# First-batch attention terms moved to the vector engine, a single drain semaphore for f1, and a per-chunk wait for yT reuse

A Trainium2 kernel in raw Bass, reviewed for correctness before it was run.

## The reference

~~~python
import numpy as np
import jax
import jax.numpy as jnp
def _softmax(x, axis=-1):
    return jax.nn.softmax(x, axis=axis)
def _gelu(x):
    return jax.nn.gelu(x, approximate=True)
def _silu(x):
    return jax.nn.silu(x)
def _sigmoid(x):
    return jax.nn.sigmoid(x)
def _layernorm(x, axis=-1, eps=1e-05):
    m = jnp.mean(x, axis=axis, keepdims=True)
    v = jnp.var(x, axis=axis, keepdims=True)
    return (x - m) / jnp.sqrt(v + eps)
def _scatter_add(tgt, idx, src, axis=0):
    return tgt.at[idx].add(src)
def _segment_sum(src, seg, n):
    return jax.ops.segment_sum(src, seg, n)
kernel_name = 'mk_adj_seq_d1_adj_r2_ac45ef'
def setup_inputs(seed: int=0):
    np.random.seed(seed)
    _w = jnp.asarray
    def _rec_inputs():
        import jax
        import jax.numpy as jnp
        _gk = jax.random.key(seed)
        x = -0.0005207 + 1.001 * jax.random.normal(jax.random.fold_in(_gk, 1), (8, 2048, 128), jnp.float32)
        _w = (1.0 + jnp.arange(2048, dtype=jnp.float32)) ** (-0.5)
        _w = _w / _w.mean()
        _pij = jnp.clip(0.000976562 * _w[:, None] * _w[None, :], 0.0, 1.0)
        _a = jax.random.uniform(jax.random.fold_in(_gk, 2), (8, 2048, 2048)) < _pij
        _a = jnp.logical_or(_a, jnp.eye(2048, dtype=bool))
        _af = _a.astype(jnp.float32)
        _af = _af * jax.random.uniform(jax.random.fold_in(_gk, 3), (8, 2048, 2048), jnp.float32, 0.05, 1)
        adj = _af
        return (x, adj)
    x, adj = _rec_inputs()
    def _L0_gnn_setup():
        import jax, jax.numpy as jnp
        import numpy as np
        ALPHA = 0.2
        key = jax.random.key(seed)
        ks = jax.random.split(key, 6)
        B, N, F_IN, F_OUT = (4, 2048, 128, 128)
        return {'input': jax.random.normal(ks[0], (B, N, F_IN), dtype=jnp.float32), 'adj': jax.random.uniform(ks[1], (B, N, N), dtype=jnp.float32), 'W': jax.random.normal(ks[2], (F_IN, F_OUT), dtype=jnp.float32) * (np.sqrt(2.0) / np.sqrt(F_IN)), 'a1': jax.random.normal(ks[3], (F_OUT, 1), dtype=jnp.float32) * 0.1, 'a2': jax.random.normal(ks[4], (F_OUT, 1), dtype=jnp.float32) * 0.1, 'bias': jax.random.normal(ks[5], (N, F_OUT), dtype=jnp.float32) * 0.02}
    _L0_gnn_all = _L0_gnn_setup()
    _L0_gnn_in = {k: v for k, v in _L0_gnn_all.items() if k in ('W', 'a1', 'a2', 'bias')}
    del _L0_gnn_all
    return {'x': x, 'adj': adj, 'L0_gnn_W': _L0_gnn_in['W'], 'L0_gnn_a1': _L0_gnn_in['a1'], 'L0_gnn_a2': _L0_gnn_in['a2'], 'L0_gnn_bias': _L0_gnn_in['bias']}
def reference(x, adj, L0_gnn_W, L0_gnn_a1, L0_gnn_a2, L0_gnn_bias):
    import jax
    import jax.numpy as jnp
    def _L0_gnn_ref(input, adj, W, a1, a2, bias):
        import jax, jax.numpy as jnp
        import numpy as np
        ALPHA = 0.2
        h = jnp.einsum('bnf,fo->bno', input, W)
        f1 = h @ a1
        f2 = h @ a2
        e = f1 + jnp.swapaxes(f2, 1, 2)
        e = jnp.where(e >= 0, e, ALPHA * e)
        attention = jax.nn.softmax(adj * e, axis=1)
        h_prime = jnp.einsum('bij,bjo->bio', attention, h) + bias[None, :, :]
        return h_prime + input
    x = _L0_gnn_ref(x, adj, L0_gnn_W, L0_gnn_a1, L0_gnn_a2, L0_gnn_bias)
    return x
_drawn_inputs = setup_inputs
def setup_inputs(seed=0):
    import zlib
    import numpy as np
    out = dict(_drawn_inputs(seed))
    spreads = {}
    factors = {'L0_gnn_a1': 3.197, 'L0_gnn_a2': 2.793, 'L0_gnn_bias': 2.837}
    for name, (base, spread) in spreads.items():
        noise = np.random.default_rng([zlib.crc32(name.encode()), seed]).standard_normal(out[name].shape)
        drawn = base * np.exp(spread * noise) if base else spread * noise
        out[name] = jnp.asarray(drawn.astype(out[name].dtype))
    for name, factor in factors.items():
        out[name] = (out[name] * factor).astype(out[name].dtype)
    return out
~~~

## The kernel before

This version passed the check below.

~~~python
from contextlib import ExitStack
import concourse.bass as bass
from concourse import mybir
ALU = mybir.AluOpType
ACT = mybir.ActivationFunctionType
AX_X = mybir.AxisListType.X
F32 = mybir.dt.float32
F32R = mybir.dt.float32r
P = 128
CHUNK = 512
SLOPE = 0.2
NEG_BIG = -3.4028234663852886e38
AT_BANKS = 3
BLOCK_BUFS = 4
UNIT_COLS = 256
UNIT_BUFS = 4
def gat_kernel(
    nc: bass.Bass,
    x: bass.AP,
    adj: bass.AP,
    W: bass.AP,
    a1: bass.AP,
    a2: bass.AP,
    bias: bass.AP,
    out: bass.AP,
):
    B, N, F = x.shape
    O = W.shape[1]
    assert F == P and O == P and N % CHUNK == 0
    BLOCKS = N // P
    CHUNKS = N // CHUNK
    PER_CHUNK = CHUNK // P
    AT_PER_BATCH = BLOCKS * CHUNKS
    UNITS = N // UNIT_COLS
    PER_UNIT = UNIT_COLS // P
    assert UNITS % UNIT_BUFS == 0 and BLOCKS % BLOCK_BUFS == 0
    at_bank = [i % AT_BANKS for i in range(AT_PER_BATCH)]
    def chunk_before(i):
        j = i - 1
        while at_bank[j % AT_PER_BATCH] != at_bank[i]:
            j -= 1
        return j
    O_PIECES = [(1 + q // 2, q % 2, "O", q) for q in range(CHUNKS)]
    F_PIECES = [(10, 1, "F", 0)]
    PER_BODY = len(O_PIECES) + len(F_PIECES)
    SPLIT = 1
    FIRST_SPLIT = CHUNKS - SPLIT
    DOTS = [(kind, q) for q in range(CHUNKS) for kind in range(2)]
    FOLDS = 2
    DOT_STEPS = [0, 1, 2, 3, 4, 5, 6, 7]
    SUM_STEP = 9
    COPY_F2_STEP = 10
    ADD_STEPS = [10, 11, 12, 13]
    assert len(DOTS) == len(DOT_STEPS) and CHUNKS == len(ADD_STEPS)
    assert SUM_STEP < F_PIECES[0][0] and F_PIECES[-1][0] + 2 < BLOCKS
    def pieces(first, last):
        found = ([] if first else O_PIECES) + ([] if last else F_PIECES)
        return sorted(found)
    def side_base(b):
        if isinstance(b, int) and b == 0:
            return 0
        if isinstance(b, int) and b == B:
            return PER_BODY * (b - 1)
        return PER_BODY * b - len(O_PIECES)
    HALVES = [slice(0, BLOCKS // 2), slice(BLOCKS // 2, BLOCKS)]
    adj_units = adj.rearrange("b (t p) (u c) -> b u p t c", p=P, c=UNIT_COLS)
    x_rows = x.rearrange("b (t p) f -> b p t f", p=P)
    out_rows = out.rearrange("b (t p) f -> b p t f", p=P)
    bias_rows = bias.rearrange("(t p) f -> p t f", p=P)
    f1_dram = nc.dram_tensor("f1_dram", [BLOCKS, P], F32).ap()
    with ExitStack() as ctx:
        def sb(name, shape, dtype=F32):
            return ctx.enter_context(nc.sbuf_tensor(name, shape, dtype))
        def psum(name, shape):
            return ctx.enter_context(nc.psum_tensor(name, shape, F32))
        def sem(name):
            return ctx.enter_context(nc.semaphore(name))
        adj_sb = sb("adj_sb", [P, UNIT_BUFS, BLOCKS, UNIT_COLS])
        block = sb("block", [P, BLOCK_BUFS, N])
        f1_all = sb("f1_all", [P, 2, N])
        f1_rows = sb("f1_rows", [BLOCKS, P])
        f_new = sb("f_new", [P, 2, BLOCKS])
        f2_all = sb("f2_all", [P, 2, BLOCKS])
        x_in = sb("x_in", [P, 2, BLOCKS, F])
        products = sb("products", [P, 2, BLOCKS, F])
        bias_sb = sb("bias_sb", [P, BLOCKS, F])
        yT_sb = sb("yT_sb", [P, N])
        out_sb = sb("out_sb", [P, BLOCKS, O])
        xn = sb("xn", [P, 2, F])
        E_hi = sb("E_hi", [P, 2, SPLIT, CHUNK], F32R)
        E_lo = sb("E_lo", [P, 2, SPLIT, CHUNK], F32R)
        xn_hi = sb("xn_hi", [P, 2, F], F32R)
        xn_lo = sb("xn_lo", [P, 2, F], F32R)
        chunk_max = sb("chunk_max", [P, 2, CHUNKS])
        neg_max = sb("neg_max", [P, 2, 1])
        z_sum = sb("z_sum", [P, 2, 1])
        z_inv = sb("z_inv", [P, 2, 1])
        ident = sb("ident", [P, P])
        w_sb = sb("w_sb", [P, O])
        wa_rows = sb("wa_rows", [P, 2, F])
        wT = sb("wT", [P, P])
        a12 = sb("a12", [P, 2])
        yT_ps = psum("yT_ps", [P, CHUNKS, CHUNK])
        at_ps = psum("at_ps", [P, AT_BANKS, CHUNK])
        side_ps = psum("side_ps", [P, CHUNK])
        weights_landed = sem("weights_landed")
        bias_landed = sem("bias_landed")
        x_landed = sem("x_landed")
        x_added = sem("x_added")
        first_f2 = sem("first_f2")
        multiplied = sem("multiplied")
        dots_done = sem("dots_done")
        first_f1 = sem("first_f1")
        f1_stored = sem("f1_stored")
        f1_spread = sem("f1_spread")
        f2_copied = sem("f2_copied")
        adj_landed = [sem(f"adj_landed{i}") for i in range(UNIT_BUFS)]
        zeroed = sem("zeroed")
        ident_ready = sem("ident_ready")
        wT_made = sem("wT_made")
        wT_copied = sem("wT_copied")
        wa_made = sem("wa_made")
        wa_ready = sem("wa_ready")
        adj_transposed = sem("adj_transposed")
        t_done = sem("t_done")
        e_done = sem("e_done")
        s_done = sem("s_done")
        max_done = sem("max_done")
        exp_done = sem("exp_done")
        inv_done = sem("inv_done")
        xn_done = sem("xn_done")
        hi_done = sem("hi_done")
        lo_done = sem("lo_done")
        xn_hi_done = sem("xn_hi_done")
        xn_lo_done = sem("xn_lo_done")
        mm_done = sem("mm_done")
        yT_copied = sem("yT_copied")
        first_made = sem("first_made")
        first_drained = [sem("first_drained_act"), sem("first_drained_dve")]
        side_made = sem("side_made")
        side_drained = sem("side_drained")
        out_stored = sem("out_stored")
        code = ctx.enter_context(nc.Block())
        def batches(eng, body):
            body(0, True, False)
            with eng.Fori(1, B - 1) as b:
                body(b, False, False)
            body(B - 1, False, True)
        def wait(eng, s, value):
            if not isinstance(value, int) or value > 0:
                eng.wait_ge(s, value)
        def parity(b):
            return b % 2
        def first_piece(q):
            return f1_all[:, 0, q * CHUNK:(q + 1) * CHUNK], yT_ps[:, q, :]
        def quarter(q):
            return slice(q * PER_CHUNK, (q + 1) * PER_CHUNK)
        @code.sync
        def _(sp):
            sp.dma_start(w_sb[:], W).then_inc(weights_landed, 16)
            sp.dma_start(a12[:, 0:1], a1).then_inc(weights_landed, 16)
            sp.dma_start(a12[:, 1:2], a2).then_inc(weights_landed, 16)
            for half in HALVES:
                sp.dma_start(x_in[:, 0, half], x_rows[0, :, half]).then_inc(x_landed, 16)
            def load_adj(b, m, wait_for):
                if wait_for is not None:
                    sp.wait_ge(adj_transposed, wait_for)
                sp.dma_start(adj_sb[:, m % UNIT_BUFS], adj_units[b, m]).then_inc(
                    adj_landed[m % UNIT_BUFS], 16)
            def load_x(b, first):
                if first:
                    sp.wait_ge(first_f1, 1)
                    sp.wait_ge(multiplied, 1)
                else:
                    sp.wait_ge(xn_hi_done, BLOCKS * (b - 1))
                for half in HALVES:
                    sp.dma_start(x_in[:, parity(b), half], x_rows[b, :, half]).then_inc(x_landed, 16)
            def store_out(b):
                sp.wait_ge(side_drained, side_base(b + 1) + len(O_PIECES))
                sp.dma_start(out_rows[b], out_sb[:]).then_inc(out_stored, 16)
            def spread_f1(b):
                sp.wait_ge(side_drained, side_base(b))
                sp.dma_start(f1_dram, f1_rows[:]).then_inc(f1_stored, 16)
                sp.wait_ge(f1_stored, 16 * b)
                sp.dma_start(f1_all[:, parity(b), :].rearrange("p (o i) -> p o i", o=1),
                             f1_dram.rearrange("(o t) p -> o (t p)", o=1).partition_broadcast(P)).then_inc(f1_spread, 16)
            per_unit = PER_UNIT * CHUNKS
            def load_batch(b, first, last):
                for m in range(UNITS):
                    count = b * UNITS + m - UNIT_BUFS + 1
                    if not first and m == 6:
                        store_out(b - 1)
                    if not first and m == 1:
                        spread_f1(b)
                    load_adj(b, m, None if first and m < UNIT_BUFS else count * per_unit)
                    if first and m == 1:
                        for half in HALVES:
                            sp.dma_start(bias_sb[:, half], bias_rows[:, half]).then_inc(bias_landed, 16)
                    if not last and m == 2:
                        load_x(b + 1, first)
            batches(sp, load_batch)
            for q in range(CHUNKS):
                sp.wait_ge(side_drained, side_base(B) + q + 1)
                rows = slice(q * PER_CHUNK, (q + 1) * PER_CHUNK)
                sp.dma_start(out_rows[B - 1, :, rows], out_sb[:, rows]).then_inc(out_stored, 16)
            sp.wait_ge(out_stored, 16 * (B - 1 + CHUNKS))
        @code.gpsimd
        def _(pool):
            pool.memset(ident[:], 0.0).then_inc(zeroed, 1)
            pool.wait_ge(zeroed, 1)
            pool.affine_select(out=ident[:], in_=ident[:], compare_op=ALU.not_equal, fill=1.0, base=0,
                               pattern=[[-1, P]], channel_multiplier=1).then_inc(ident_ready, 1)
            def multiply(b, kind, q):
                if (kind, q) == DOTS[0]:
                    pool.wait_ge(x_landed, 32 * (b + 1))
                wa = wa_rows[:, kind:kind + 1, :].broadcast_to([P, PER_CHUNK, F])
                pool.tensor_tensor(products[:, kind, quarter(q), :], x_in[:, parity(b), quarter(q), :], wa,
                                   ALU.mult).then_inc(multiplied, 1)
            def fold(b, i):
                kind, q = DOTS[i]
                width = F
                for step in range(FOLDS):
                    width //= 2
                    low = products[:, kind, quarter(q), 0:width]
                    pool.wait_ge(multiplied, CHUNKS + (len(DOTS) * (b - 1) + i) * (FOLDS + 1) + step + 1)
                    pool.tensor_tensor(low, low, products[:, kind, quarter(q), width:2 * width], ALU.add
                                       ).then_inc(multiplied, 1)
            def copy_f2(b):
                if isinstance(b, int) and b == 0:
                    pool.wait_ge(first_f2, BLOCKS)
                else:
                    pool.wait_ge(dots_done, b)
                pool.tensor_copy(f2_all[:, parity(b), :], f_new[:, 1, :]).then_inc(f2_copied, 1)
            def add_bias(b, q):
                pool.tensor_tensor(out_sb[:, quarter(q), :], x_in[:, parity(b), quarter(q), :],
                                   bias_sb[:, quarter(q), :], ALU.add).then_inc(x_added, 1)
            def split(b, n, k):
                pool.tensor_tensor(xn_hi[:, n % 2, :], x_in[:, parity(b), n, :],
                                   z_inv[:, n % 2, :].broadcast_to([P, F]), ALU.mult).then_inc(xn_hi_done, 1)
                pool.wait_ge(xn_hi_done, k + 1)
                pool.wait_ge(xn_done, k + 1)
                pool.tensor_tensor(xn_lo[:, n % 2, :], xn[:, n % 2, :], xn_hi[:, n % 2, :].bitcast(F32),
                                   ALU.subtract).then_inc(xn_lo_done, 1)
                for i in range(SPLIT):
                    pool.wait_ge(hi_done, SPLIT * k + i + 1)
                    c = FIRST_SPLIT + i
                    pool.tensor_tensor(E_lo[:, n % 2, i, :], block[:, n % BLOCK_BUFS, c * CHUNK:(c + 1) * CHUNK],
                                       E_hi[:, n % 2, i, :].bitcast(F32), ALU.subtract).then_inc(lo_done, 1)
            pool.wait_ge(wa_ready, 2)
            pool.wait_ge(x_landed, 32)
            for q in range(CHUNKS):
                multiply(0, 1, q)
            copy_f2(0)
            pool.wait_ge(bias_landed, 32)
            def body(b, first, last):
                for n in range(BLOCKS):
                    k = BLOCKS * b + n
                    if n == ADD_STEPS[0]:
                        wait(pool, out_stored, 16 * b)
                    pool.wait_ge(inv_done, k + 1)
                    wait(pool, mm_done, CHUNKS * (k - 1))
                    pool.tensor_tensor(xn[:, n % 2, :], x_in[:, parity(b), n, :],
                                       z_inv[:, n % 2, :].broadcast_to([P, F]), ALU.mult).then_inc(xn_done, 1)
                    split(b, n, k)
                    if not last:
                        for i, step in enumerate(DOT_STEPS):
                            if n == step:
                                multiply(b + 1, *DOTS[i])
                                fold(b + 1, i)
                        if n == COPY_F2_STEP:
                            copy_f2(b + 1)
                    if n in ADD_STEPS:
                        add_bias(b, ADD_STEPS.index(n))
            batches(pool, body)
        @code.scalar
        def _(act):
            def take_f1(count):
                act.wait_ge(side_made, count)
                act.copy(f1_rows[:], side_ps[0:BLOCKS, 0:P]).then_inc(side_drained, 1)
            def add_f(b, n, count):
                wait(act, mm_done, CHUNKS * (count - BLOCK_BUFS + 1))
                act.activation(block[:, n % BLOCK_BUFS, :], f1_all[:, parity(b), :], ACT.Identity,
                               bias=f2_all[:, parity(b), n:n + 1], scale=1.0).then_inc(t_done, 1)
            act.wait_ge(wT_made, 1)
            act.copy(wT[:], side_ps[:, 0:P]).then_inc(wT_copied, 1)
            for kind in range(2):
                act.wait_ge(wa_made, kind + 1)
                act.copy(wa_rows[:, kind, :], at_ps[:, kind, 0:F]).then_inc(wa_ready, 1)
            for r in range(BLOCKS):
                act.wait_ge(multiplied, r // PER_CHUNK + 1)
                product = products[:, 1, r, :]
                act.activation(product, product, ACT.Identity, bias=0.0, scale=1.0,
                               accum_out=f_new[:, 1, r:r + 1]).then_inc(first_f2, 1)
            for q in range(0, CHUNKS, 2):
                act.wait_ge(first_made, q + 1)
                act.copy(*first_piece(q)).then_inc(first_drained[0], 1)
            for engine in range(2):
                act.wait_ge(first_drained[engine], CHUNKS // 2)
            act.wait_ge(f2_copied, 1)
            add_f(0, 0, 0)
            add_f(0, 1, 1)
            def body(b, first, last):
                todo = [(step, place, kind, part, i) for i, (step, place, kind, part)
                        in enumerate(pieces(first, last))]
                def side(step, place):
                    for s, p, kind, part, i in todo:
                        if (s, p) == (step, place) and kind == "F":
                            take_f1(side_base(b) + i + 1)
                for n in range(BLOCKS):
                    k = BLOCKS * b + n
                    side(n - 1, 1)
                    if n + 2 < BLOCKS:
                        add_f(b, n + 2, k + 2)
                    elif not last:
                        if n + 2 == BLOCKS:
                            act.wait_ge(f1_spread, 16 * (b + 1))
                            act.wait_ge(f2_copied, b + 2)
                        add_f(b + 1, n + 2 - BLOCKS, k + 2)
                    act.wait_ge(max_done, k + 1)
                    wait(act, inv_done, k - 1)
                    E = block[:, n % BLOCK_BUFS, :]
                    act.activation(E, E, ACT.Exp, bias=neg_max[:, n % 2, :], scale=1.0,
                                   accum_out=z_sum[:, n % 2, :]).then_inc(exp_done, 1)
                    act.wait_ge(exp_done, k + 1)
                    for i in range(SPLIT):
                        c = FIRST_SPLIT + i
                        act.copy(E_hi[:, n % 2, i, :], E[:, c * CHUNK:(c + 1) * CHUNK]).then_inc(hi_done, 1)
                    side(n, 0)
                    if n == 0 and not first:
                        copy_yT(b - 1, CHUNKS)
            def copy_yT(b, chunks):
                for c in range(chunks):
                    act.wait_ge(mm_done, CHUNKS * (BLOCKS * b + BLOCKS - 1) + c + 1)
                    act.copy(yT_sb[:, c * CHUNK:(c + 1) * CHUNK], yT_ps[:, c, :]).then_inc(yT_copied, 1)
            batches(act, body)
            copy_yT(B - 1, CHUNKS // 2)
        @code.vector
        def _(dve):
            def leaky(n, count, cols):
                dve.wait_ge(t_done, count + 1)
                t = block[:, n % BLOCK_BUFS, cols]
                dve.scalar_tensor_tensor(out=t, in0=t, scalar=SLOPE, in1=t, op0=ALU.mult,
                                         op1=ALU.max).then_inc(e_done, 1)
            def add_residual(b, part, count):
                dve.wait_ge(side_made, count)
                dve.wait_ge(x_added, CHUNKS * b + part + 1)
                rows = out_sb[:, quarter(part), :]
                dve.tensor_tensor(rows, side_ps[:].rearrange("p (r o) -> p r o", o=O), rows, ALU.add
                                  ).then_inc(side_drained, 1)
            def sum_dots(b):
                dve.wait_ge(multiplied, CHUNKS + len(DOTS) * (FOLDS + 1) * b)
                if isinstance(b, int) and b == 1:
                    dve.wait_ge(first_made, CHUNKS)
                else:
                    dve.wait_ge(side_made, side_base(b - 1))
                dve.wait_ge(f2_copied, b)
                dve.tensor_reduce(f_new[:], products[:, :, :, 0:F >> FOLDS], AX_X, ALU.add
                                  ).then_inc(dots_done, 1)
            def invert(n, count):
                dve.wait_ge(exp_done, count + 1)
                wait(dve, xn_hi_done, count - 1)
                dve.reciprocal(z_inv[:, n % 2, :], z_sum[:, n % 2, :]).then_inc(inv_done, 1)
            FIRST_COLS, OTHER_COLS = slice(0, CHUNK), slice(CHUNK, N)
            counts = [dve.alloc_register(f"chunk_count{i}") for i in range(2)]
            dve.reg_mov(counts[0], AT_PER_BATCH + 1)
            dve.wait_ge(wa_ready, 1)
            dve.wait_ge(x_landed, 32)
            for r in range(BLOCKS):
                dve.tensor_tensor_reduce(products[:, 0, r, :], x_in[:, 0, r, :], wa_rows[:, 0, :], 1.0, 0.0,
                                         ALU.mult, ALU.add, f_new[:, 0, r:r + 1]).then_inc(first_f1, 1)
            for q in range(1, CHUNKS, 2):
                dve.wait_ge(first_made, q + 1)
                dve.tensor_copy(*first_piece(q)).then_inc(first_drained[1], 1)
            leaky(0, 0, FIRST_COLS)
            leaky(0, 0, OTHER_COLS)
            def body(b, first, last):
                todo = [(step, place, kind, part, i) for i, (step, place, kind, part)
                        in enumerate(pieces(first, last))]
                def side(step, place):
                    for s, p, kind, part, i in todo:
                        if (s, p) == (step, place) and kind == "O":
                            add_residual(b - 1, part, side_base(b) + i + 1)
                static = first or last
                for n in range(BLOCKS):
                    k = BLOCKS * b + n
                    for c in range(CHUNKS):
                        at = n * CHUNKS + c
                        if c < 2:
                            dve.wait_ge(e_done, 2 * k + c + 1)
                        if static:
                            dve.wait_ge(adj_transposed, CHUNKS * k + c + 1)
                        else:
                            dve.wait_ge(adj_transposed, counts[at % 2])
                            dve.reg_add(counts[(at + 1) % 2], counts[at % 2], 1)
                        chunk = block[:, n % BLOCK_BUFS, c * CHUNK:(c + 1) * CHUNK]
                        dve.tensor_tensor_reduce(chunk, at_ps[:, at_bank[at], :], chunk, 1.0, NEG_BIG,
                                                 ALU.mult, ALU.max, chunk_max[:, n % 2, c:c + 1]
                                                 ).then_inc(s_done, 1)
                        if c == 0 and not (first and n == 0):
                            invert((n - 1) % BLOCKS, k - 1)
                    side(n - 1, 1)
                    if n == SUM_STEP and not last:
                        sum_dots(b + 1)
                    more = not (last and n == BLOCKS - 1)
                    if more:
                        leaky((n + 1) % BLOCKS, k + 1, FIRST_COLS)
                    dve.wait_ge(s_done, CHUNKS * (k + 1))
                    wait(dve, exp_done, k - 1)
                    dve.tensor_reduce(neg_max[:, n % 2, :], chunk_max[:, n % 2, :], AX_X, ALU.max,
                                      negate=True).then_inc(max_done, 1)
                    if more:
                        leaky((n + 1) % BLOCKS, k + 1, OTHER_COLS)
                    side(n, 0)
            batches(dve, body)
            invert(BLOCKS - 1, B * BLOCKS - 1)
            for c in range(CHUNKS // 2, CHUNKS):
                dve.wait_ge(mm_done, CHUNKS * (BLOCKS * B - 1) + c + 1)
                dve.tensor_copy(yT_sb[:, c * CHUNK:(c + 1) * CHUNK], yT_ps[:, c, :]).then_inc(yT_copied, 1)
            for q in range(CHUNKS):
                add_residual(B - 1, q, side_base(B) + q + 1)
        @code.tensor
        def _(pe):
            def transpose_chunk(b, n, c):
                m, half = n // PER_UNIT, n % PER_UNIT
                at = n * CHUNKS + c
                if c == 0 and half == 0:
                    pe.wait_ge(adj_landed[m % UNIT_BUFS], 16 * (UNITS // UNIT_BUFS * b + m // UNIT_BUFS + 1))
                wait(pe, s_done, AT_PER_BATCH * b + chunk_before(at) + 1)
                for r in range(PER_CHUNK):
                    last = pe.transpose(at_ps[:, at_bank[at], r * P:(r + 1) * P],
                                        adj_sb[:, m % UNIT_BUFS, c * PER_CHUNK + r, half * P:(half + 1) * P],
                                        ident[:])
                last.then_inc(adj_transposed, 1)
            def multiply_chunk(b, n, c):
                count = BLOCKS * b + n
                if c == 0:
                    pe.wait_ge(xn_done, count + 1)
                if n == 0:
                    wait(pe, yT_copied, CHUNKS * b)
                if c < FIRST_SPLIT:
                    pe.matmul(yT_ps[:, c, :], xn[:, n % 2, :], block[:, n % BLOCK_BUFS, c * CHUNK:(c + 1) * CHUNK],
                              start=(n == 0), stop=(n == BLOCKS - 1)).then_inc(mm_done, 1)
                    return
                i = c - FIRST_SPLIT
                pe.wait_ge(xn_hi_done, count + 1)
                pe.wait_ge(hi_done, SPLIT * count + i + 1)
                pe.matmul(yT_ps[:, c, :], xn_hi[:, n % 2, :], E_hi[:, n % 2, i, :], start=(n == 0), stop=False)
                pe.wait_ge(xn_lo_done, count + 1)
                pe.matmul(yT_ps[:, c, :], xn_lo[:, n % 2, :], E_hi[:, n % 2, i, :], start=False, stop=False)
                pe.wait_ge(lo_done, SPLIT * count + i + 1)
                pe.matmul(yT_ps[:, c, :], xn_hi[:, n % 2, :], E_lo[:, n % 2, i, :], start=False,
                          stop=(n == BLOCKS - 1)).then_inc(mm_done, 1)
            def side_piece(b, kind, part, count):
                wait(pe, side_drained, count - 1)
                if kind == "F":
                    pe.wait_ge(dots_done, b)
                    pe.transpose(side_ps[0:BLOCKS, 0:P], f_new[:, 0, :], ident[:]).then_inc(side_made, 1)
                else:
                    if part == 0:
                        pe.wait_ge(yT_copied, CHUNKS * (b + 1))
                    for i in range(PER_CHUNK):
                        r = part * PER_CHUNK + i
                        last = pe.matmul(side_ps[:, i * P:(i + 1) * P], yT_sb[:, r * P:(r + 1) * P], w_sb[:],
                                         start=True, stop=True)
                    last.then_inc(side_made, 1)
            pe.wait_ge(ident_ready, 1)
            pe.wait_ge(weights_landed, 48)
            pe.transpose(side_ps[:, 0:P], w_sb[:], ident[:]).then_inc(wT_made, 1)
            pe.wait_ge(wT_copied, 1)
            for kind in range(2):
                pe.matmul(at_ps[:, kind, 0:F], a12[:, kind:kind + 1].broadcast_to([P, P]), wT[:],
                          start=True, stop=True).then_inc(wa_made, 1)
            for q in range(CHUNKS):
                pe.wait_ge(first_f1, PER_CHUNK * (q + 1))
                for i in range(PER_CHUNK):
                    r = q * PER_CHUNK + i
                    last = pe.transpose(yT_ps[:, q, i * P:(i + 1) * P], f_new[:, 0, r:r + 1].broadcast_to([P, P]),
                                        ident[:])
                last.then_inc(first_made, 1)
            pe.wait_ge(wa_ready, 2)
            for c in range(AT_BANKS):
                transpose_chunk(0, 0, c)
            for engine in range(2):
                pe.wait_ge(first_drained[engine], CHUNKS // 2)
            def body(b, first, last):
                todo = [(step, place, kind, part, i) for i, (step, place, kind, part)
                        in enumerate(pieces(first, last))]
                def side(step, place):
                    for s, p, kind, part, i in todo:
                        if (s, p) == (step, place):
                            side_piece(b - 1 if kind == "O" else b + 1, kind, part, side_base(b) + i + 1)
                for n in range(BLOCKS):
                    transpose_chunk(b, n, CHUNKS - 1)
                    for c in range(CHUNKS):
                        if n > 0:
                            multiply_chunk(b, n - 1, c)
                        elif not first:
                            multiply_chunk(b - 1, BLOCKS - 1, c)
                        if c < CHUNKS - 1:
                            if n + 1 < BLOCKS:
                                transpose_chunk(b, n + 1, c)
                            elif not last:
                                transpose_chunk(b + 1, 0, c)
                        if c == 1:
                            side(n, 0)
                    side(n, 1)
            batches(pe, body)
            for c in range(CHUNKS):
                multiply_chunk(B - 1, BLOCKS - 1, c)
            for q in range(CHUNKS):
                side_piece(B - 1, "O", q, side_base(B) + q + 1)
_INS = ["x", "adj", "L0_gnn_W", "L0_gnn_a1", "L0_gnn_a2", "L0_gnn_bias"]
def kernel(**inputs):
    import numpy as _np
    import concourse.bacc as _bacc
    from concourse import mybir as _mybir
    from concourse.bass_utils import run_bass_kernel_spmd as _run
    nc = _bacc.Bacc("TRN2", target_bir_lowering=False, num_devices=1)
    arrays, args = {}, []
    for name in _INS:
        a = _np.ascontiguousarray(inputs[name])
        arrays[f"in_{name}_dram"] = a
        args.append(nc.dram_tensor(f"in_{name}_dram", a.shape, _mybir.dt.from_np(a.dtype), kind="ExternalInput").ap())
    args.append(nc.dram_tensor("out_0_dram", tuple(inputs["x"].shape), F32, kind="ExternalOutput").ap())
    gat_kernel(nc, *args)
    r = _run(nc, [arrays], core_ids=[0])
    return r.results[0]["out_0_dram"]
~~~

## The change

The start-up for batch 0 is simplified. VectorE computes both dot products itself, f1 into `f_new` and f2 straight into `f2_all`, so Pool's products and ScalarE's accumulating copies for f2 go away. ScalarE alone then drains the broadcast f1 from PSUM, behind one semaphore. At each batch boundary TensorE also starts the next batch's accumulation chunk by chunk, as each `yT_ps` bank is copied out, instead of waiting for all four.

~~~diff
--- before.py
+++ after.py
@@ -135,9 +135,9 @@
         xn_lo_done = sem("xn_lo_done")
         mm_done = sem("mm_done")
         yT_copied = sem("yT_copied")
         first_made = sem("first_made")
-        first_drained = [sem("first_drained_act"), sem("first_drained_dve")]
+        first_drained = sem("first_drained")
         side_made = sem("side_made")
         side_drained = sem("side_drained")
         out_stored = sem("out_stored")
         code = ctx.enter_context(nc.Block())
@@ -150,10 +150,8 @@
             if not isinstance(value, int) or value > 0:
                 eng.wait_ge(s, value)
         def parity(b):
             return b % 2
-        def first_piece(q):
-            return f1_all[:, 0, q * CHUNK:(q + 1) * CHUNK], yT_ps[:, q, :]
         def quarter(q):
             return slice(q * PER_CHUNK, (q + 1) * PER_CHUNK)
         @code.sync
         def _(sp):
@@ -169,9 +167,8 @@
                     adj_landed[m % UNIT_BUFS], 16)
             def load_x(b, first):
                 if first:
                     sp.wait_ge(first_f1, 1)
-                    sp.wait_ge(multiplied, 1)
                 else:
                     sp.wait_ge(xn_hi_done, BLOCKS * (b - 1))
                 for half in HALVES:
                     sp.dma_start(x_in[:, parity(b), half], x_rows[b, :, half]).then_inc(x_landed, 16)
@@ -221,16 +218,13 @@
                 width = F
                 for step in range(FOLDS):
                     width //= 2
                     low = products[:, kind, quarter(q), 0:width]
-                    pool.wait_ge(multiplied, CHUNKS + (len(DOTS) * (b - 1) + i) * (FOLDS + 1) + step + 1)
+                    pool.wait_ge(multiplied, (len(DOTS) * (b - 1) + i) * (FOLDS + 1) + step + 1)
                     pool.tensor_tensor(low, low, products[:, kind, quarter(q), width:2 * width], ALU.add
                                        ).then_inc(multiplied, 1)
             def copy_f2(b):
-                if isinstance(b, int) and b == 0:
-                    pool.wait_ge(first_f2, BLOCKS)
-                else:
-                    pool.wait_ge(dots_done, b)
+                pool.wait_ge(dots_done, b)
                 pool.tensor_copy(f2_all[:, parity(b), :], f_new[:, 1, :]).then_inc(f2_copied, 1)
             def add_bias(b, q):
                 pool.tensor_tensor(out_sb[:, quarter(q), :], x_in[:, parity(b), quarter(q), :],
                                    bias_sb[:, quarter(q), :], ALU.add).then_inc(x_added, 1)
@@ -245,13 +239,10 @@
                     pool.wait_ge(hi_done, SPLIT * k + i + 1)
                     c = FIRST_SPLIT + i
                     pool.tensor_tensor(E_lo[:, n % 2, i, :], block[:, n % BLOCK_BUFS, c * CHUNK:(c + 1) * CHUNK],
                                        E_hi[:, n % 2, i, :].bitcast(F32), ALU.subtract).then_inc(lo_done, 1)
-            pool.wait_ge(wa_ready, 2)
-            pool.wait_ge(x_landed, 32)
-            for q in range(CHUNKS):
-                multiply(0, 1, q)
-            copy_f2(0)
+            pool.wait_ge(first_f1, BLOCKS)
+            pool.wait_ge(first_f2, BLOCKS)
             pool.wait_ge(bias_landed, 32)
             def body(b, first, last):
                 for n in range(BLOCKS):
                     k = BLOCKS * b + n
@@ -285,20 +276,15 @@
             act.copy(wT[:], side_ps[:, 0:P]).then_inc(wT_copied, 1)
             for kind in range(2):
                 act.wait_ge(wa_made, kind + 1)
                 act.copy(wa_rows[:, kind, :], at_ps[:, kind, 0:F]).then_inc(wa_ready, 1)
-            for r in range(BLOCKS):
-                act.wait_ge(multiplied, r // PER_CHUNK + 1)
-                product = products[:, 1, r, :]
-                act.activation(product, product, ACT.Identity, bias=0.0, scale=1.0,
-                               accum_out=f_new[:, 1, r:r + 1]).then_inc(first_f2, 1)
-            for q in range(0, CHUNKS, 2):
+            for q in range(CHUNKS):
                 act.wait_ge(first_made, q + 1)
-                act.copy(*first_piece(q)).then_inc(first_drained[0], 1)
-            for engine in range(2):
-                act.wait_ge(first_drained[engine], CHUNKS // 2)
-            act.wait_ge(f2_copied, 1)
+                act.copy(f1_all[:, 0, q * CHUNK:(q + 1) * CHUNK], yT_ps[:, q, :]).then_inc(first_drained, 1)
+            act.wait_ge(first_drained, CHUNKS)
+            act.wait_ge(first_f2, 1)
             add_f(0, 0, 0)
+            act.wait_ge(first_f2, BLOCKS)
             add_f(0, 1, 1)
             def body(b, first, last):
                 todo = [(step, place, kind, part, i) for i, (step, place, kind, part)
                         in enumerate(pieces(first, last))]
@@ -313,9 +299,9 @@
                         add_f(b, n + 2, k + 2)
                     elif not last:
                         if n + 2 == BLOCKS:
                             act.wait_ge(f1_spread, 16 * (b + 1))
-                            act.wait_ge(f2_copied, b + 2)
+                            act.wait_ge(f2_copied, b + 1)
                         add_f(b + 1, n + 2 - BLOCKS, k + 2)
                     act.wait_ge(max_done, k + 1)
                     wait(act, inv_done, k - 1)
                     E = block[:, n % BLOCK_BUFS, :]
@@ -347,14 +333,14 @@
                 rows = out_sb[:, quarter(part), :]
                 dve.tensor_tensor(rows, side_ps[:].rearrange("p (r o) -> p r o", o=O), rows, ALU.add
                                   ).then_inc(side_drained, 1)
             def sum_dots(b):
-                dve.wait_ge(multiplied, CHUNKS + len(DOTS) * (FOLDS + 1) * b)
+                dve.wait_ge(multiplied, len(DOTS) * (FOLDS + 1) * b)
                 if isinstance(b, int) and b == 1:
                     dve.wait_ge(first_made, CHUNKS)
                 else:
                     dve.wait_ge(side_made, side_base(b - 1))
-                dve.wait_ge(f2_copied, b)
+                    dve.wait_ge(f2_copied, b - 1)
                 dve.tensor_reduce(f_new[:], products[:, :, :, 0:F >> FOLDS], AX_X, ALU.add
                                   ).then_inc(dots_done, 1)
             def invert(n, count):
                 dve.wait_ge(exp_done, count + 1)
@@ -362,16 +348,14 @@
                 dve.reciprocal(z_inv[:, n % 2, :], z_sum[:, n % 2, :]).then_inc(inv_done, 1)
             FIRST_COLS, OTHER_COLS = slice(0, CHUNK), slice(CHUNK, N)
             counts = [dve.alloc_register(f"chunk_count{i}") for i in range(2)]
             dve.reg_mov(counts[0], AT_PER_BATCH + 1)
-            dve.wait_ge(wa_ready, 1)
+            dve.wait_ge(wa_ready, 2)
             dve.wait_ge(x_landed, 32)
-            for r in range(BLOCKS):
-                dve.tensor_tensor_reduce(products[:, 0, r, :], x_in[:, 0, r, :], wa_rows[:, 0, :], 1.0, 0.0,
-                                         ALU.mult, ALU.add, f_new[:, 0, r:r + 1]).then_inc(first_f1, 1)
-            for q in range(1, CHUNKS, 2):
-                dve.wait_ge(first_made, q + 1)
-                dve.tensor_copy(*first_piece(q)).then_inc(first_drained[1], 1)
+            for kind, to, made in ((0, f_new[:, 0, :], first_f1), (1, f2_all[:, 0, :], first_f2)):
+                for r in range(BLOCKS):
+                    dve.tensor_tensor_reduce(products[:, kind, r, :], x_in[:, 0, r, :], wa_rows[:, kind, :], 1.0,
+                                             0.0, ALU.mult, ALU.add, to[:, r:r + 1]).then_inc(made, 1)
             leaky(0, 0, FIRST_COLS)
             leaky(0, 0, OTHER_COLS)
             def body(b, first, last):
                 todo = [(step, place, kind, part, i) for i, (step, place, kind, part)
@@ -435,9 +419,9 @@
                 count = BLOCKS * b + n
                 if c == 0:
                     pe.wait_ge(xn_done, count + 1)
                 if n == 0:
-                    wait(pe, yT_copied, CHUNKS * b)
+                    wait(pe, yT_copied, CHUNKS * (b - 1) + c + 1)
                 if c < FIRST_SPLIT:
                     pe.matmul(yT_ps[:, c, :], xn[:, n % 2, :], block[:, n % BLOCK_BUFS, c * CHUNK:(c + 1) * CHUNK],
                               start=(n == 0), stop=(n == BLOCKS - 1)).then_inc(mm_done, 1)
                     return
@@ -479,10 +463,9 @@
                 last.then_inc(first_made, 1)
             pe.wait_ge(wa_ready, 2)
             for c in range(AT_BANKS):
                 transpose_chunk(0, 0, c)
-            for engine in range(2):
-                pe.wait_ge(first_drained[engine], CHUNKS // 2)
+            pe.wait_ge(first_drained, CHUNKS)
             def body(b, first, last):
                 todo = [(step, place, kind, part, i) for i, (step, place, kind, part)
                         in enumerate(pieces(first, last))]
                 def side(step, place):
~~~

## The check

The check is the build for the chip, then a run in the instruction-level simulator with its race detector on. The run must end, and the outputs must be finite and agree with the reference within bounds. The ways it can end:

A. it passes
B. a data race: two accesses to the same memory (SBUF, PSUM or DRAM) that nothing orders, a PSUM bank conflict among them
C. a semaphore race: a wait that different increments can meet, or an increment or clear that is not ordered with a wait and can change what the wait sees
D. deadlock or hang: instructions wait on each other for ever, whether the build finds the cycle, the simulator stops, or the run times out
E. NaN or inf turns up in an output or on the way
F. wrong values: finite, but they differ from the reference by more than the check allows
G. a read of memory that was never written or still holds another tile's data, or an access out of bounds
H. the build refuses the kernel: no space, an operand or instruction that the hardware rules do not allow, or a check of the builder such as low-precision accumulation
I. the chip stops the program with an error

## The review, before the run

Sizes: B=8, BLOCKS=16, CHUNKS=4, 8 DOTS, FOLDS=2.

**`yT_ps` reuse (the place deserving least trust).** The wait is now `wait(pe, yT_copied, CHUNKS * (b - 1) + c + 1)`.
- ScalarE's `copy_yT(b-1, CHUNKS)` copies c=0..3 in order, one increment each. Bank c of batch b-1 is therefore free at exactly 4(b-1)+c+1.
- For b=0 the values are -3..0, and `wait` skips them. For b=7 they are 25..28, and `copy_yT(6)` reaches 28.
- Each chunk is 512 fp32, one bank. TensorE may write bank c while ScalarE reads bank c+1, which is legal. Per the Trainium skill's PSUM page, a `start` clears written-bits only in its own bank.
- `yT_sb` no longer gets its order from this wait, but `side_piece` still has `pe.wait_ge(yT_copied, CHUNKS * (b + 1))` at part 0.
- The tail increments from VectorE come only after mm_done exceeds 4·127, past every partial wait.
- TensorE now runs ahead on `mm_done` while `copy_yT` waits. All those increments are TensorE's, in order, and the waits are `>=`.

**`multiplied`.** The four start-up increments are gone, and `CHUNKS +` is dropped from both users.
- Each dot makes three increments. `fold(1,0)` waits for 1, then 2.
- `sum_dots(1)` waits for 24 = 8·3. Every later batch adds 24.

**`f2_copied`.** It now reaches b after `copy_f2(b)`.
- ScalarE's `wait_ge(f2_copied, b + 1)` before `add_f(b+1, ...)` matches.
- `sum_dots(b)` for b≥2 waits for b-1, which is the last Pool reader of `f_new[:, 1]`.
- For b=1 nothing has read `f_new[:, 1]`. TensorE's reads of `f_new[:, 0]` are closed by `first_made` ≥ 4. Inside the loop the argument is at least 2, so the else branch is right.

**`products`.** VectorE writes both kinds at start-up. Pool first overwrites them in `multiply(1, ...)`, after waiting for BLOCKS on `first_f1` and on `first_f2`. Safe.

**`f2_all[:, 0]`.**
- ScalarE reads column 0 after `first_f2` ≥ 1 and later columns after 16. Columns VectorE is still writing are disjoint from column 0. TensorE already read `f_new` columns this way in the earlier version.
- Pool's overwrite in `copy_f2(2)` waits `dots_done` ≥ 2. VectorE reaches that in batch 1, after `t_done` values that follow all batch-0 `add_f` reads.

**`f1_all[:, 0]` and `first_drained`.** ScalarE makes four increments and itself waits for 4 before reading, which closes the same-engine read-after-write. TensorE waits for 4 before its first accumulation into `yT_ps`. No user of the old two-element list or of `first_piece` is left.

**`x_landed`.** `sp.wait_ge(multiplied, 1)` is dropped, so the question is whether Pool still waits for 32.
- It does not: its first wait is 64, in `multiply(1, ...)`. Only VectorE waits for 32, and `first_f1` ≥ 1 proves it has passed.
- The batch-2 load waits `xn_hi_done` ≥ 16, which follows Pool's wait for 64.
- Pool's reads of `x_in[:, 0]` and `wa_rows` are ordered through VectorE's waits and `first_f1`/`first_f2`. Such transitive order was already relied on: TensorE reads `block` behind `xn_done`.

**Deadlock.** VectorE's 32 start-up reductions need only `wa_ready` ≥ 2 and x. TensorE then makes `first_made`, ScalarE drains, and `add_f(0,0)` releases `leaky`. SP's wait at m=2 needs only `first_f1`. There is no cycle, and the `yT_copied` wait is weaker than before.

**Operands and numerics.** `to[:, r:r+1]` slices an access pattern, as `E[:, ...]` already does. The f2 reduction is the same fp32 form as f1's. All 16 `f2_all` columns and all `products` are written before use. The extra register expressions on TensorE are few beside its existing ones.

Chances: A 92%, B 3%, C 2%, D 1%, E 0.3%, F 0.7%, G 0.3%, H 0.5%, I 0.2%.

Forecast: A

## The result

The version passed the check.

## Why

The pass fits the counts in the code. Each semaphore that lost increments (`multiplied`, `f2_copied`) has its remaining waits lowered by the same amount.

**`yT_ps` at a batch boundary.** This is the one change of ordering inside the steady loop; the `multiplied` and `f2_copied` waits there only shift by a constant. `wait(pe, yT_copied, CHUNKS * (b - 1) + c + 1)` lets the next batch write bank c once ScalarE has copied it. In `copy_yT`, ScalarE copies c = 0, 1, 2, 3 in that order with one increment each. The value 4(b-1)+c+1 is therefore reached exactly when bank c of batch b-1 is out.
- For b = 0 the values are -3 to 0, and the helper's `value > 0` skips them.
- Without the `+ 1`, the `start` matmul could overwrite a bank still being read.
- If two engines shared these copies, as in the tail, a count could no longer name a bank. The tail's VectorE copies wait for `mm_done` above 4·127, after every such partial wait.
- The weaker wait no longer covers all of `yT_sb`. `pe.wait_ge(yT_copied, CHUNKS * (b + 1))` in `side_piece` still does.

**`multiplied`.** Pool's four start-up products are gone, and both waits drop `CHUNKS +`. Eight dots of three increments give 24 per batch, which is what `len(DOTS) * (FOLDS + 1) * b` asks. Had the term stayed in `fold`, the first fold for batch 1 would wait for 5 right after Pool's own first increment. Only Pool raises this semaphore, so it would hang.

**`f2_copied`.** The copy for batch 0 is gone, so the value is b after `copy_f2(b)`.
- ScalarE asks `b + 1` before it uses batch b+1.
- In `sum_dots(b)` the wait moved under `else` and asks `b - 1`. That protects the previous `f_new[:, 1, :]`, which Pool must have copied before VectorE overwrites it.
- Had `dve.wait_ge(f2_copied, b)` stayed, `sum_dots(1)` would wait for `copy_f2(1)`. That copy itself waits for `dots_done` from `sum_dots(1)`, so there would be a cycle.

**`x_landed`.** SP now starts the batch-1 load after `first_f1` ≥ 1. VectorE has then passed its wait for 32, and Pool's first wait is 64. Pool's reads of `x_in[:, 0]` are ordered through `pool.wait_ge(first_f1, BLOCKS)` and the matching `first_f2` line.

**`f2_all[:, 0]` and `products`.** VectorE writes `f2_all` one column at a time. ScalarE reads column 0 after one increment of `first_f2` and the other columns after 16. Pool overwrites `products` only after both waits for BLOCKS. Pool next writes parity 0 in `copy_f2(2)`, behind `dots_done` ≥ 2. VectorE gives that in batch 1, after every batch-0 `add_f`.

**`first_drained`.** ScalarE makes four increments. Both ScalarE and TensorE wait for `CHUNKS`.

**Not settled.** The result gives only the pass. It shows neither the margin to the error bounds nor whether the change saves time. The failing slips above are derived from the code, not run.

## On a chip

The check ran in a simulator, so chip timing and the chip's own rounding in the fp32 and float32r arithmetic stay open; nothing shown measures them here. The new overlap, TensorE starting the next batch in one `yT_ps` bank while ScalarE reads another, is of the kind the Trainium skill's PSUM page reports as clean on trn2 because the banks differ, but this kernel was not run there.

## The review in hindsight

The forecast was right. The deciding step was to recount four of the semaphores whose increments or waits changed (`multiplied`, `f2_copied`, `x_landed`, `first_drained`) and match every remaining wait on them to the new totals. For `yT_copied` it matched the value 4(b-1)+c+1 to the copy order in `copy_yT`, and checked b = 0, the last batch (b = 7) and the tail separately.

It also asked what the old, stronger waits had guarded besides their obvious target. It found the full `yT_copied` wait still present in `side_piece`, and the new reason why `x_landed` may run ahead.

One sentence rests on less than the others: "The extra register expressions on TensorE are few beside its existing ones." No register count backs it, so only the build settled that point.

## What to carry to other kernels

When a start-up stage is removed, list every semaphore it incremented and recompute each wait on it, constant offsets included. A leftover offset can make an engine wait for increments that only it could make. When a full wait is split into per-bank waits, check that the freeing increments come from one engine in bank order, and find what else the full wait was protecting.
